# A change to a kernel

A Trainium2 kernel in Tile for eight cores. Each change is traced through the code before it is run; then its result is given, and at the end why.

## The inputs

From the reference program:

~~~python
kernel_name = 'mk_macaron_d1_jaxref_r4_f91575'
~~~

The reference program's inputs, by name, type and shape, before any split over the cores:

~~~text
L0_attn_x: bfloat16 [8, 1024, 256]
L0_attn_W_kv: bfloat16 [256, 64]
L0_attn_g_kv: bfloat16 [64]
L0_attn_W_kdec: bfloat16 [64, 256]
L0_attn_W_vdec: bfloat16 [64, 256]
L0_attn_W_q: bfloat16 [256, 128]
L0_attn_W_qdec: bfloat16 [128, 256]
L0_attn_W_krope: bfloat16 [256, 512]
L0_attn_W_qrope: bfloat16 [128, 512]
L0_attn_W_o: bfloat16 [256, 256]
L0_ffn_W: bfloat16 [256, 256]
L0_ffn_b: bfloat16 [256]
L0_ffn_R: bfloat16 [8, 256]
L0_ffn_A: bfloat16 [8, 16, 256]
L0_ffn_B: bfloat16 [8, 256, 16]
~~~

## The kernel

This version passes the check below.

~~~python
import numpy as np
import concourse.bass as bass
from concourse import mybir
ACT = mybir.ActivationFunctionType
ALU = mybir.AluOpType
AX = mybir.AxisListType
F32 = mybir.dt.float32
BF = mybir.dt.bfloat16
T = 1024
D = 256
NH = 16
NT = 8
QB = 256
NB = 4
E = 8
SCALE = 1.0 / float(np.sqrt(48.0))
GROUPS = [list(range(8))]
def input_shard_spec():
    return {"L0_attn_x": (("core_a", "core_b", "hbm"), None, None)}
def _table():
    inv = 1.0 / 10000.0 ** (np.arange(0, 32, 2, dtype=np.float32) / 32)
    fr = np.outer(np.arange(T, dtype=np.float32), inv)
    tab = np.concatenate([np.cos(fr), np.cos(fr), -np.sin(fr), np.sin(fr)], -1)
    return np.ascontiguousarray(
        tab.reshape(NT, 128, 64).transpose(1, 0, 2).reshape(128, NT * 64)
    ).astype(np.float32)
def kernel(tc, ins, outs):
    nc = tc.nc
    PE, V, S, G, SP = nc.tensor, nc.vector, nc.scalar, nc.gpsimd, nc.sync
    out = outs[0]
    x = ins["L0_attn_x"]
    g = {k.replace("L0_attn_", "").replace("L0_ffn_", "f"): v for k, v in ins.items()}
    S.preload_act_table_set("natural_log_exp_and_others")
    tab_d = nc.inline_tensor(_table(), name="rope_tab")
    tb_d = nc.inline_tensor(
        np.tile(-4e-6 * np.arange(8, dtype=np.float32), (128, 1)), name="tb_tab"
    )
    from contextlib import ExitStack
    with ExitStack() as es:
        cpool = es.enter_context(tc.sbuf_pool(name="const", bufs=1))
        wpool = es.enter_context(tc.sbuf_pool(name="work", bufs=3))
        ppool = es.enter_context(tc.sbuf_pool(name="probs", bufs=6))
        ps_s = es.enter_context(tc.psum_pool(name="ps_s", bufs=2))
        ps_a = es.enter_context(tc.psum_pool(name="ps_a", bufs=1))
        ps_m = es.enter_context(tc.psum_pool(name="ps_m", bufs=3))
        def ct(shape, dt, name):
            return cpool.tile(shape, dt, name=name)
        def wt(shape, dt, name):
            return wpool.tile(shape, dt, name=name, tag=name)
        def mbank(dt):
            return ps_m.tile([128, 512 if dt == F32 else 1024], dt, name="m", tag="m")
        ident = ct([128, 128], BF, "ident")
        G.memset(ident[:], 1.0)
        G.affine_select(
            ident[:], ident[:], pattern=[[1, 128]], compare_op=ALU.is_equal,
            fill=0.0, base=0, channel_multiplier=-1,
        )
        x_sb = ct([128, NT, D], BF, "x_sb")
        def load_x(b, eng):
            eng.dma_start(
                out=x_sb[:, 2 * b : 2 * b + 2, :],
                in_=x[0, b * QB : (b + 1) * QB, :].rearrange("(t p) d -> p t d", p=128),
            )
        load_x(0, SP)
        w_ld = ct([128, 2, 256], BF, "w_ld")
        SP.dma_start(out=w_ld[:], in_=g["fW"].rearrange("(c p) d -> p c d", p=128))
        a_ld = ct([128, 256], BF, "a_ld")
        SP.dma_start(out=a_ld[:], in_=g["fA"].rearrange("e r d -> (e r) d"))
        r_ld = ct([8, 256], BF, "r_ld")
        SP.dma_start(out=r_ld[:], in_=g["fR"][:, :])
        tb = ct([128, 8], F32, "tb")
        G.dma_start(out=tb[:], in_=tb_d[:])
        b_ld = ct([128, 2, E, 16], BF, "b_ld")
        for c in range(2):
            SP.dma_start(
                out=b_ld[:, c, :, :],
                in_=g["fB"][:, c * 128 : (c + 1) * 128, :].rearrange("e p r -> p e r"),
            )
        load_x(1, G)
        bias_row = ct([128, 512], BF, "bias_row")
        V.memset(bias_row[:], 0.0)
        SP.dma_start(out=bias_row[0:1, 0:256], in_=g["fb"].rearrange("(o d) -> o d", o=1))
        SP.dma_start(out=bias_row[0:1, 256:512], in_=g["fb"].rearrange("(o d) -> o d", o=1))
        wq = ct([128, 2, 128], BF, "wq")
        SP.dma_start(out=wq[:], in_=g["W_q"].rearrange("(c p) d -> p c d", p=128))
        wkv = ct([128, 2, 64], BF, "wkv")
        SP.dma_start(out=wkv[:], in_=g["W_kv"].rearrange("(c p) d -> p c d", p=128))
        gkv = ct([64, 1], BF, "gkv")
        G.dma_start(out=gkv[:], in_=g["g_kv"].rearrange("(p o) -> p o", o=1))
        wkd_l = ct([64, 512], BF, "wkd_l")
        G.dma_start(out=wkd_l[:, 0:256], in_=g["W_kdec"][:, :])
        G.dma_start(out=wkd_l[:, 256:512], in_=g["W_vdec"][:, :])
        wkr = ct([128, 2, 512], BF, "wkr")
        SP.dma_start(out=wkr[:], in_=g["W_krope"].rearrange("(c p) d -> p c d", p=128))
        tab = ct([128, NT, 64], F32, "tab")
        SP.dma_start(out=tab[:].rearrange("p t d -> p (t d)"), in_=tab_d[:])
        wqr = ct([128, 512], BF, "wqr")
        G.dma_start(out=wqr[:], in_=g["W_qrope"][:, :])
        wqd = ct([128, 256], BF, "wqd")
        G.dma_start(out=wqd[:], in_=g["W_qdec"][:, :])
        load_x(2, SP)
        load_x(3, SP)
        wo_l = ct([128, 2, 256], BF, "wo_l")
        SP.dma_start(out=wo_l[:], in_=g["W_o"].rearrange("(c p) o -> p c o", p=128))
        ones_row = ct([128, 128], BF, "ones_row")
        V.memset(ones_row[:], 0.0)
        V.memset(ones_row[0:1, :], 0.5)
        eps5 = ct([128, 1], F32, "eps5")
        V.memset(eps5[:], 1e-5)
        eps6 = ct([128, 1], F32, "eps6")
        V.memset(eps6[:], 1e-6)
        x1 = ct([128, NT, D], BF, "x1")
        qP = ct([128, 8, T], BF, "qP")
        kP = ct([128, 8, T], BF, "kP")
        vaug = ct([128, NT, 2, 2, 4, 32], BF, "vaug")
        G.memset(vaug[:, :, :, 0, :, 16:32], 0.0)
        G.memset(vaug[:, :, :, 1, :, 0:16], 0.0)
        dones = ct([128, 2, 32], BF, "dones")
        G.memset(dones[:], 0.0)
        G.memset(dones[:, 0, 0:16], 1.0)
        G.memset(dones[:, 1, 16:32], 1.0)
        zer = ct([128, 512], BF, "zer")
        V.memset(zer[:], 0.0)
        tms = {}
        for nm in "kq":
            for par in range(2):
                t_ = ct([128, 16, 64], BF, f"tm{nm}{par}")
                G.memset(t_[:, :, 48:64], 0.0)
                tms[nm, par] = t_
        kvs = []
        for par in range(2):
            t_ = ct([128, 2, 128], BF, f"kvn{par}")
            G.memset(t_[:, :, 64:128], 0.0)
            kvs.append(t_)
        gkvf = ct([64, 1], F32, "gkvf")
        G.tensor_copy(gkvf[:], gkv[:])
        kvT = ct([128, T], BF, "kvT")
        qcT = ct([128, T], BF, "qcT")
        wcat = ct([128, 2, 392], BF, "wcat")
        bT = ct([128, 256], BF, "bT")
        wkd = ct([128, 512], BF, "wkd")
        V.memset(wkd[64:128, :], 0.0)
        wo = ct([128, 2, 256], BF, "wo")
        def prep_w():
            pts = []
            for c in range(2):
                pt = mbank(BF)
                pts.append(pt)
                for oc in range(2):
                    PE.transpose(
                        pt[:, oc * 128 : oc * 128 + 128],
                        w_ld[:, oc, c * 128 : c * 128 + 128],
                        ident[:],
                    )
                PE.transpose(pt[:, 256:384], a_ld[:, c * 128 : c * 128 + 128], ident[:])
                PE.transpose(
                    pt[:, 384:392], r_ld[:, c * 128 : c * 128 + 128], ident[0:8, 0:8]
                )
            yield 0.6
            for c in range(2):
                S.copy(wcat[:, c, 256:392], pts[c][:, 256:392])
            for c in range(2):
                S.mul(wcat[:, c, 0:256], pts[c][:, 0:256], 0.5)
            yield 0.1
        def prep_b():
            pt = mbank(BF)
            for oc in range(2):
                PE.transpose(
                    pt[:, oc * 128 : oc * 128 + 128],
                    b_ld[:, oc, :, :].rearrange("p e r -> p (e r)"),
                    ident[:],
                )
            yield 0.5
            S.mul(bT[:], pt[:, 0:256], 0.5)
            yield 0.1
        def prep_kd():
            S.mul(wkd[0:64, :], wkd_l[:], gkvf[:])
            yield 0.1
        def prep_o():
            perm = ct([128, 128], BF, "perm")
            G.tensor_copy(
                perm[:].rearrange("p (j o d) -> p j o d", j=4, o=2),
                ident[:].rearrange("p (o j d) -> p j o d", j=4, o=2),
            )
            yield 1.0
            po = mbank(F32)
            for c in range(2):
                PE.matmul(
                    po[:, c * 256 : c * 256 + 256], perm[:], wo_l[:, c, :],
                    start=True, stop=True,
                )
            yield 0.8
            V.tensor_copy(wo[:].rearrange("p c o -> p (c o)"), po[:])
            yield 0.1
        def _ix(b, t):
            if isinstance(t, slice):
                return slice(2 * b + t.start, 2 * b + t.stop)
            return 2 * b + t
        def layernorm(xin, res):
            mv = wt([128, 2, 2], F32, "mv")
            sts = [wt([128, 6], F32, f"st{t}") for t in range(2)]
            for t in range(2):
                V.bn_stats(sts[t][:], xin(t))
            for t in range(2):
                V.bn_aggr(mv[:, t, :], sts[t][:])
            yield 1.0
            rs = wt([128, 2], F32, "rs")
            S.activation(rs[:], mv[:, :, 1], ACT.Ln, bias=eps5[:])
            S.activation(rs[:], rs[:], ACT.Exp, scale=-0.5)
            yield 0.6
            xn = wt([128, 2, D], BF, "xn")
            for t in range(2):
                V.tensor_scalar(
                    xn[:, t, :], xin(t), mv[:, t, 0:1], rs[:, t : t + 1],
                    op0=ALU.subtract, op1=ALU.mult,
                )
            yield 0.6
            pt = mbank(BF)
            ptv = pt[:, 0:512].rearrange("p (t c k) -> p t c k", t=2, c=2)
            for t in range(2):
                for c in range(2):
                    PE.transpose(
                        ptv[:, t, c, :], xn[:, t, c * 128 : c * 128 + 128], ident[:]
                    )
            yield 0.6
            xt = wt([128, 2, 2, 128], BF, "xt")
            V.tensor_copy(xt[:], ptv)
            res.append(xt)
            yield 0.45
        def ffn(xin, dst):
            res = []
            yield from layernorm(xin, res)
            xt = res[0]
            pa = mbank(F32)
            hl = pa[:, 0:272].rearrange("p (t c) -> p t c", t=2)
            pgt = pa[:, 272:400].bitcast(BF).rearrange("p (t k) -> p t k", t=2)
            for t in range(2):
                for c in range(2):
                    PE.matmul(
                        hl[:, t, :], xt[:, t, c, :], wcat[:, c, 256:392],
                        start=(c == 0), stop=(c == 1),
                    )
            py = mbank(F32)
            PE.matmul(py[:], ones_row[:], bias_row[:], start=True, stop=False)
            for t in range(2):
                for c in range(2):
                    PE.matmul(
                        py[:, t * 256 : t * 256 + 256], xt[:, t, c, :], wcat[:, c, 0:256],
                        start=False, stop=False,
                    )
            yield 0.6
            lg = wt([128, 2, E], F32, "lg")
            m8 = wt([128, 2, E], F32, "m8")
            V.tensor_tensor(
                lg[:], hl[:, :, 128:136], tb[:].unsqueeze(1).to_broadcast([128, 2, E]),
                op=ALU.add,
            )
            yield 0.2
            for t in range(2):
                V.max(m8[:, t, :], lg[:, t, :])
            yield 0.25
            d = wt([128, 2, E], F32, "d")
            V.tensor_tensor(
                d[:], lg[:], m8[:, :, 0:1].to_broadcast([128, 2, E]), op=ALU.subtract
            )
            msk = wt([128, 2, E], F32, "msk")
            V.tensor_tensor(
                msk[:], lg[:], m8[:, :, 1:2].to_broadcast([128, 2, E]), op=ALU.is_ge
            )
            yield 0.25
            e = wt([128, 2, E], F32, "e")
            S.activation(e[:], d[:], ACT.Exp)
            yield 0.3
            em = wt([128, 2, E], F32, "em")
            V.tensor_tensor(em[:], e[:], msk[:], op=ALU.mult)
            ss = wt([128, 2], F32, "ss")
            V.reduce_sum(ss[:], e[:], axis=AX.X)
            yield 0.2
            s2 = wt([128, 2], F32, "s2")
            V.reduce_sum(s2[:], em[:], axis=AX.X)
            yield 0.2
            V.scalar_tensor_tensor(s2[:], ss[:], 1e-6, s2[:], op0=ALU.mult, op1=ALU.add)
            yield 0.2
            r = wt([128, 2], F32, "r")
            V.reciprocal(r[:], s2[:])
            yield 0.2
            gh = wt([128, 2, 128], BF, "gh")
            for t in range(2):
                V.scalar_tensor_tensor(
                    gh[:, t, :].rearrange("p (e r) -> p e r", e=E),
                    hl[:, t, 0:128].rearrange("p (e r) -> p e r", e=E),
                    r[:, t : t + 1],
                    em[:, t, :].unsqueeze(2).to_broadcast([128, E, 16]),
                    op0=ALU.mult, op1=ALU.mult,
                )
            yield 0.6
            for t in range(2):
                PE.transpose(pgt[:, t, :], gh[:, t, :], ident[:])
            yield 0.45
            ghT = wt([128, 2, 128], BF, "ghT")
            V.tensor_copy(ghT[:], pgt)
            yield 0.35
            for t in range(2):
                PE.matmul(
                    py[:, t * 256 : t * 256 + 256], ghT[:, t, :], bT[:],
                    start=False, stop=(t == 1),
                )
            yield 0.6
            V.tensor_tensor(
                dst, xin(slice(0, 2)), py[:].rearrange("p (t d) -> p t d", t=2), op=ALU.add
            )
            yield 0.8
        def rope(b, t, nm, xt):
            early = b < 2
            tt = 2 * b + t
            ts = slice(tt * 128, tt * 128 + 128)
            dstP = kP if nm == "k" else qP
            cosb = tab[:, tt, 0:32].unsqueeze(1).to_broadcast([128, 16, 32])
            sinb = (
                tab[:, tt, 32:64]
                .rearrange("p (s d) -> p s d", s=2)
                .unsqueeze(1)
                .to_broadcast([128, 16, 2, 16])
            )
            cp = S.copy if early else V.tensor_copy
            tm = tms[nm, tt % 2]
            raw = mbank(F32)
            if nm == "k":
                for c in range(2):
                    PE.matmul(
                        raw[:], xt[:, t, c, :], wkr[:, c, :],
                        start=(c == 0), stop=(c == 1),
                    )
            else:
                PE.matmul(raw[:], qcT[:, ts], wqr[:], start=True, stop=True)
            yield 0.6
            m1 = wt([128, 512], BF, "m1")
            m2 = wt([128, 512], BF, "m2")
            if early:
                rw = wt([128, 512], BF, "rw")
                S.copy(rw[:], raw[:])
                yield 0.65
            else:
                rw = raw
            V.tensor_tensor(
                m1[:].rearrange("p (h d) -> p h d", d=32),
                rw[:].rearrange("p (h d) -> p h d", d=32),
                cosb, op=ALU.mult,
            )
            V.tensor_tensor(
                m2[:].rearrange("p (h s d) -> p h s d", s=2, d=16),
                rw[:].rearrange("p (h s d) -> p h s d", s=2, d=16)[:, :, ::-1, :],
                sinb, op=ALU.mult,
            )
            pc = mbank(F32)
            if nm == "k":
                PE.matmul(pc[:], kvT[:, ts], wkd[:], start=True, stop=True)
            else:
                PE.matmul(pc[:, 0:256], qcT[:, ts], wqd[:], start=True, stop=True)
            yield 1.3
            (V if early else G).tensor_tensor(
                tm[:, :, 0:32],
                m1[:].rearrange("p (h d) -> p h d", d=32),
                m2[:].rearrange("p (h d) -> p h d", d=32),
                op=ALU.add,
            )
            cp(tm[:, :, 32:48], pc[:, 0:256].rearrange("p (h d) -> p h d", d=16))
            if nm == "k":
                for o in range(2):
                    cp(
                        vaug[:, tt, :, o, :, 16 * o : 16 * o + 16],
                        pc[:, 256:512].rearrange(
                            "p (G o j d) -> p o G j d", G=2, o=2, j=4
                        )[:, o],
                    )
            yield (0.6 if early else 1.3)
            pt = mbank(BF)
            ptv = pt[:].rearrange("p (x k) -> p x k", x=8)
            for p in range(8):
                PE.transpose(
                    ptv[:, p, :],
                    tm[:, 2 * p : 2 * p + 2, :].rearrange("p a e -> p (a e)"),
                    ident[:],
                )
            yield 0.9
            (S.copy if early and nm == "k" else V.tensor_copy)(dstP[:, :, ts], ptv)
            yield 0.8
        def proj(b):
            early = b < 2
            gapr = 1.3 if early else 2.0
            t0 = b * QB
            tok = slice(t0, t0 + QB)
            res = []
            yield from layernorm(lambda t: x1[:, _ix(b, t), :], res)
            xt = res[0]
            xtv = xt[:].rearrange("p t c k -> p c t k")
            pq = mbank(F32)
            pk = pq[:, 256:384].rearrange("p (t k) -> p t k", t=2)
            pkt = pq[:, 384:512].bitcast(BF).rearrange("p (t k) -> p t k", t=2)
            for t in range(2):
                for c in range(2):
                    PE.matmul(
                        pk[:, t, :], xt[:, t, c, :], wkv[:, c, :],
                        start=(c == 0), stop=(c == 1),
                    )
            for c in range(2):
                PE.matmul(
                    pq[:, 0:256].rearrange("p (t k) -> p t k", t=2), wq[:, c, :], xtv[:, c],
                    start=(c == 0), stop=(c == 1),
                )
            yield 0.9
            kmv = wt([128, 2, 2], F32, "kmv")
            sts = [wt([128, 6], F32, f"kst{t}") for t in range(2)]
            (S.copy if early else V.tensor_copy)(qcT[:, tok], pq[:, 0:256])
            for t in range(2):
                V.bn_stats(sts[t][:], pk[:, t, :])
            for t in range(2):
                V.bn_aggr(kmv[:, t, :], sts[t][:])
            for t in range(2):
                spawn(f"rq{b}{t}", rope(b, t, "q", xt), 0.6 + gapr * t)
                spawn(f"rk{b}{t}", rope(b, t, "k", xt), 0.6 + gapr * (2 + t))
            yield 0.6
            ms = wt([128, 2], F32, "ms")
            V.tensor_tensor(ms[:], kmv[:, :, 0], kmv[:, :, 0], op=ALU.mult)
            yield 0.2
            V.tensor_tensor(ms[:], ms[:], kmv[:, :, 1], op=ALU.add)
            yield 0.2
            S.activation(ms[:], ms[:], ACT.Ln, bias=eps6[:])
            S.activation(ms[:], ms[:], ACT.Exp, scale=-0.5)
            yield 0.6
            kvn = kvs[b % 2]
            for t in range(2):
                V.tensor_scalar_mul(kvn[:, t, 0:64], pk[:, t, :], ms[:, t : t + 1])
            yield 0.5
            for t in range(2):
                PE.transpose(pkt[:, t, :], kvn[:, t, :], ident[:])
            yield 0.45
            V.tensor_copy(kvT[:, tok], pkt.rearrange("p t k -> p (t k)"))
            yield 0.3
        LAG = 3
        def attention(b, res):
            att = wt([128, 2, QB], BF, "att")
            res.append(att)
            pend = []
            def av(G_, o, kb, q0, prv, acc, last):
                if o == 0 and kb == 0:
                    for j in range(4):
                        PE.matmul(
                            acc[32 * j : 32 * j + 32, :], zer[:, 0:32], zer[:],
                            start=True, stop=False, tile_position=(0, 32 * j),
                        )
                for isnum in (True, False):
                    for j in range(4):
                        c0 = q0 if isnum else QB + q0
                        PE.matmul(
                            acc[32 * j : 32 * j + 32, c0 : c0 + QB - q0],
                            vaug[:, kb, G_, o, j, :] if isnum else dones[:, o, :],
                            prv[:, j % 2, j // 2, :],
                            start=False,
                            stop=(o == 1 and kb == 2 * b + 1 and not isnum),
                            tile_position=(0, 32 * j),
                        )
                if last:
                    spawn(f"nrm{b}{G_}", normalise(G_, acc), 0.4)
            def normalise(G_, acc):
                numb = wt([128, QB], BF, "numb")
                V.tensor_copy(numb[:], acc[:, 0:QB])
                lden = wt([128, QB], F32, "lden")
                S.activation(lden[:], acc[:, QB : 2 * QB], ACT.Ln)
                rec = wt([128, QB], BF, "rec")
                S.activation(rec[:], lden[:], ACT.Exp, scale=-1.0)
                yield 1.0
                V.tensor_tensor(att[:, G_, :], numb[:], rec[:], op=ALU.mult)
                yield 0.4
            for G_ in range(2):
                acc = ps_a.tile([128, 2 * QB], F32, name="acc", tag="acc")
                for o in range(2):
                    for kb in range(2 * b + 2):
                        q0 = 128 if kb == 2 * b + 1 else 0
                        w = QB - q0
                        sc = ps_s.tile([128, 2, 512], F32, name="s", tag="s")
                        pr = ppool.tile([128, 2, 512], BF, name="pr", tag="pr")
                        scv = sc[:, :, 0 : 2 * w].rearrange("p a (m q) -> p a m q", m=2)
                        prv = pr[:, :, 0 : 2 * w].rearrange("p a (m q) -> p a m q", m=2)
                        for m in range(2):
                            p = 4 * G_ + 2 * o + m
                            for a in range(2):
                                PE.matmul(
                                    scv[:, a, m, :],
                                    kP[64 * a : 64 * a + 64, p, kb * 128 : kb * 128 + 128],
                                    qP[64 * a : 64 * a + 64, p, b * QB + q0 : (b + 1) * QB],
                                    start=True, stop=True,
                                )
                        S.activation(prv, scv, ACT.Exp, scale=SCALE)
                        if kb >= 2 * b:
                            mv = prv[:, :, :, 0:128]
                            G.affine_select(
                                mv, mv, pattern=[[0, 2], [0, 2], [1, 128]],
                                compare_op=ALU.is_ge, fill=0.0, base=0,
                                channel_multiplier=-1,
                            )
                        pend.append((G_, o, kb, q0, prv, acc, o == 1 and kb == 2 * b + 1))
                        if len(pend) > LAG:
                            av(*pend.pop(0))
                        yield 0.93 if q0 == 0 else 0.5
            while pend:
                av(*pend.pop(0))
                yield 0.35
        stages = [ct([128, 8, 2, D], BF, f"stage{b}") for b in range(NB)]
        cc = es.enter_context(
            tc.collective(replica_groups=GROUPS, shared_outs=[s[:] for s in stages], sems=NB)
        )
        def post(b, res):
            att = res[0]
            x2 = wt([128, 2, D], BF, "x2")
            po = mbank(F32)
            for t in range(2):
                for G_ in range(2):
                    PE.matmul(
                        po[:, t * 256 : t * 256 + 256],
                        att[:, G_, t * 128 : t * 128 + 128], wo[:, G_, :],
                        start=(G_ == 0), stop=(G_ == 1),
                    )
            yield 0.8
            V.tensor_tensor(
                x2[:], x1[:, 2 * b : 2 * b + 2, :],
                po[:].rearrange("p (t d) -> p t d", t=2), op=ALU.add,
            )
            yield 0.75
            ob = ct([128, 2, D], BF, f"ob{b}")
            yield from ffn(lambda t: x2[:, t, :], ob[:])
            inc = cc.remote_dma_broadcast_einops(
                stages[b][:], ob[:], remote_sem=cc.sems[b], repeat="R p t d -> S p R t d"
            )
            cc.wait_inc(cc.sems[b], inc, acquire=[stages[b][:]])
            for t in range(2):
                SP.dma_start(
                    out=out[:, b * QB + t * 128 : b * QB + (t + 1) * 128, :].rearrange(
                        "r p d -> p r d"
                    ),
                    in_=stages[b][:, :, t, :],
                )
            yield 0.1
        def pre(b):
            yield from ffn(
                lambda t: x_sb[:, _ix(b, t), :], x1[:, 2 * b : 2 * b + 2, :]
            )
            yield from proj(b)
        live, done, now, seq = [], {}, [0.0], [0]
        def spawn(name, gen, delay, stretch=1.0):
            seq[0] += 1
            live.append([now[0] + delay, seq[0], name, gen, stretch])
        waiting = []
        def after(name, gen, prereq, delay=0.0, stretch=1.0):
            waiting.append((name, gen, prereq, delay, stretch))
        def run():
            while live or waiting:
                for w_ in list(waiting):
                    name, gen, prereq, delay, stretch = w_
                    if all(p in done for p in prereq):
                        waiting.remove(w_)
                        seq[0] += 1
                        t_ = max([done[p] for p in prereq] + [0.0]) + delay
                        live.append([t_, seq[0], name, gen, stretch])
                live.sort(key=lambda e_: (e_[0], e_[1]))
                ent = live[0]
                now[0] = ent[0]
                lat = next(ent[3], None)
                if lat is None:
                    live.remove(ent)
                    done[ent[2]] = ent[0]
                else:
                    ent[0] += lat * ent[4]
        ropes = lambda b: [f"rq{b}0", f"rq{b}1", f"rk{b}0", f"rk{b}1"]
        nrm = lambda b: [f"a{b}", f"nrm{b}0", f"nrm{b}1"]
        res = [[] for _ in range(NB)]
        with tc.manual_schedule():
            spawn("p0", pre(0), 2.3)
            spawn("pw", prep_w(), 3.0)
            spawn("pb", prep_b(), 6.0)
            spawn("pk", prep_kd(), 7.0)
            spawn("p1", pre(1), 5.5, 1.4)
            spawn("po", prep_o(), 24.0)
            after("a0", attention(0, res[0]), ropes(0))
            after("a1", attention(1, res[1]), ["a0"] + ropes(1))
            after("p2", pre(2), ropes(1), -2.0, 1.0)
            after("a2", attention(2, res[2]), ["a1"] + ropes(2))
            after("p3", pre(3), ["a1"] + ropes(2), 0.0, 1.0)
            after("a3", attention(3, res[3]), ["a2"] + ropes(3))
            after("o0", post(0, res[0]), nrm(0) + ["a2"], 0.5, 1.3)
            after("o1", post(1, res[1]), nrm(1) + ["a2"], 6.0, 1.3)
            after("o2", post(2, res[2]), nrm(2) + ["a2"], 12.0, 1.3)
            after("o3", post(3, res[3]), nrm(3))
            run()
~~~

## The check

Each version is built for the chip and then run in the instruction-level simulator with its race detector on. The run must end, and the outputs must be finite and agree with the reference within bounds. A version can fail by a data race, a semaphore race, a deadlock, NaN or inf, wrong values, a read of memory that it has not written, or a refusal by the build. The simulator fills memory that was never written with NaN and refuses most reads of bytes that still belong to an earlier tile. Tile gives a tile its slot at its first write; tiles of one tag take their slots in the order in which the code first writes them, while other ready work may be reordered; a deadlock over slots is found when the kernel is built.

## Change 1, to the kernel above

~~~diff
--- before.py
+++ after.py
@@ -1,3 +1,4 @@
+import ml_dtypes
 import numpy as np
 import concourse.bass as bass
 from concourse import mybir
@@ -23,7 +24,7 @@
     tab = np.concatenate([np.cos(fr), np.cos(fr), -np.sin(fr), np.sin(fr)], -1)
     return np.ascontiguousarray(
         tab.reshape(NT, 128, 64).transpose(1, 0, 2).reshape(128, NT * 64)
-    ).astype(np.float32)
+    ).astype(ml_dtypes.bfloat16)
 def kernel(tc, ins, outs):
     nc = tc.nc
     PE, V, S, G, SP = nc.tensor, nc.vector, nc.scalar, nc.gpsimd, nc.sync
@@ -72,7 +73,7 @@
         G.dma_start(out=tb[:], in_=tb_d[:])
         b_ld = ct([128, 2, E, 16], BF, "b_ld")
         for c in range(2):
-            SP.dma_start(
+            S.dma_start(
                 out=b_ld[:, c, :, :],
                 in_=g["fB"][:, c * 128 : (c + 1) * 128, :].rearrange("e p r -> p e r"),
             )
@@ -92,7 +93,7 @@
         G.dma_start(out=wkd_l[:, 256:512], in_=g["W_vdec"][:, :])
         wkr = ct([128, 2, 512], BF, "wkr")
         SP.dma_start(out=wkr[:], in_=g["W_krope"].rearrange("(c p) d -> p c d", p=128))
-        tab = ct([128, NT, 64], F32, "tab")
+        tab = ct([128, NT, 64], BF, "tab")
         SP.dma_start(out=tab[:].rearrange("p t d -> p (t d)"), in_=tab_d[:])
         wqr = ct([128, 512], BF, "wqr")
         G.dma_start(out=wqr[:], in_=g["W_qrope"][:, :])
@@ -136,6 +137,13 @@
         G.tensor_copy(gkvf[:], gkv[:])
         kvT = ct([128, T], BF, "kvT")
         qcT = ct([128, T], BF, "qcT")
+        banks = [3]
+        def need(n=1):
+            while banks[0] < n:
+                yield 0.1
+            banks[0] -= n
+        def free():
+            banks[0] += 1
         wcat = ct([128, 2, 392], BF, "wcat")
         bT = ct([128, 256], BF, "bT")
         wkd = ct([128, 512], BF, "wkd")
@@ -143,6 +151,7 @@
         wo = ct([128, 2, 256], BF, "wo")
         def prep_w():
             pts = []
+            yield from need(2)
             for c in range(2):
                 pt = mbank(BF)
                 pts.append(pt)
@@ -161,8 +170,10 @@
                 S.copy(wcat[:, c, 256:392], pts[c][:, 256:392])
             for c in range(2):
                 S.mul(wcat[:, c, 0:256], pts[c][:, 0:256], 0.5)
+                free()
             yield 0.1
         def prep_b():
+            yield from need()
             pt = mbank(BF)
             for oc in range(2):
                 PE.transpose(
@@ -172,6 +183,7 @@
                 )
             yield 0.5
             S.mul(bT[:], pt[:, 0:256], 0.5)
+            free()
             yield 0.1
         def prep_kd():
             S.mul(wkd[0:64, :], wkd_l[:], gkvf[:])
@@ -183,6 +195,7 @@
                 ident[:].rearrange("p (o j d) -> p j o d", j=4, o=2),
             )
             yield 1.0
+            yield from need()
             po = mbank(F32)
             for c in range(2):
                 PE.matmul(
@@ -191,6 +204,7 @@
                 )
             yield 0.8
             V.tensor_copy(wo[:].rearrange("p c o -> p (c o)"), po[:])
+            free()
             yield 0.1
         def _ix(b, t):
             if isinstance(t, slice):
@@ -215,6 +229,7 @@
                     op0=ALU.subtract, op1=ALU.mult,
                 )
             yield 0.6
+            yield from need()
             pt = mbank(BF)
             ptv = pt[:, 0:512].rearrange("p (t c k) -> p t c k", t=2, c=2)
             for t in range(2):
@@ -225,12 +240,14 @@
             yield 0.6
             xt = wt([128, 2, 2, 128], BF, "xt")
             V.tensor_copy(xt[:], ptv)
+            free()
             res.append(xt)
             yield 0.45
         def ffn(xin, dst):
             res = []
             yield from layernorm(xin, res)
             xt = res[0]
+            yield from need()
             pa = mbank(F32)
             hl = pa[:, 0:272].rearrange("p (t c) -> p t c", t=2)
             pgt = pa[:, 272:400].bitcast(BF).rearrange("p (t k) -> p t k", t=2)
@@ -239,14 +256,6 @@
                     PE.matmul(
                         hl[:, t, :], xt[:, t, c, :], wcat[:, c, 256:392],
                         start=(c == 0), stop=(c == 1),
-                    )
-            py = mbank(F32)
-            PE.matmul(py[:], ones_row[:], bias_row[:], start=True, stop=False)
-            for t in range(2):
-                for c in range(2):
-                    PE.matmul(
-                        py[:, t * 256 : t * 256 + 256], xt[:, t, c, :], wcat[:, c, 0:256],
-                        start=False, stop=False,
                     )
             yield 0.6
             lg = wt([128, 2, E], F32, "lg")
@@ -293,12 +302,22 @@
                     em[:, t, :].unsqueeze(2).to_broadcast([128, E, 16]),
                     op0=ALU.mult, op1=ALU.mult,
                 )
-            yield 0.6
+            yield from need()
+            py = mbank(F32)
+            PE.matmul(py[:], ones_row[:], bias_row[:], start=True, stop=False)
+            for t in range(2):
+                for c in range(2):
+                    PE.matmul(
+                        py[:, t * 256 : t * 256 + 256], xt[:, t, c, :], wcat[:, c, 0:256],
+                        start=False, stop=False,
+                    )
+            yield 0.5
             for t in range(2):
                 PE.transpose(pgt[:, t, :], gh[:, t, :], ident[:])
             yield 0.45
             ghT = wt([128, 2, 128], BF, "ghT")
             V.tensor_copy(ghT[:], pgt)
+            free()
             yield 0.35
             for t in range(2):
                 PE.matmul(
@@ -309,6 +328,7 @@
             V.tensor_tensor(
                 dst, xin(slice(0, 2)), py[:].rearrange("p (t d) -> p t d", t=2), op=ALU.add
             )
+            free()
             yield 0.8
         def rope(b, t, nm, xt):
             early = b < 2
@@ -324,6 +344,7 @@
             )
             cp = S.copy if early else V.tensor_copy
             tm = tms[nm, tt % 2]
+            yield from need()
             raw = mbank(F32)
             if nm == "k":
                 for c in range(2):
@@ -339,6 +360,7 @@
             if early:
                 rw = wt([128, 512], BF, "rw")
                 S.copy(rw[:], raw[:])
+                free()
                 yield 0.65
             else:
                 rw = raw
@@ -352,6 +374,9 @@
                 rw[:].rearrange("p (h s d) -> p h s d", s=2, d=16)[:, :, ::-1, :],
                 sinb, op=ALU.mult,
             )
+            if not early:
+                free()
+            yield from need()
             pc = mbank(F32)
             if nm == "k":
                 PE.matmul(pc[:], kvT[:, ts], wkd[:], start=True, stop=True)
@@ -373,7 +398,9 @@
                             "p (G o j d) -> p o G j d", G=2, o=2, j=4
                         )[:, o],
                     )
+            free()
             yield (0.6 if early else 1.3)
+            yield from need()
             pt = mbank(BF)
             ptv = pt[:].rearrange("p (x k) -> p x k", x=8)
             for p in range(8):
@@ -384,6 +411,7 @@
                 )
             yield 0.9
             (S.copy if early and nm == "k" else V.tensor_copy)(dstP[:, :, ts], ptv)
+            free()
             yield 0.8
         def proj(b):
             early = b < 2
@@ -394,6 +422,7 @@
             yield from layernorm(lambda t: x1[:, _ix(b, t), :], res)
             xt = res[0]
             xtv = xt[:].rearrange("p t c k -> p c t k")
+            yield from need()
             pq = mbank(F32)
             pk = pq[:, 256:384].rearrange("p (t k) -> p t k", t=2)
             pkt = pq[:, 384:512].bitcast(BF).rearrange("p (t k) -> p t k", t=2)
@@ -436,6 +465,7 @@
                 PE.transpose(pkt[:, t, :], kvn[:, t, :], ident[:])
             yield 0.45
             V.tensor_copy(kvT[:, tok], pkt.rearrange("p t k -> p (t k)"))
+            free()
             yield 0.3
         LAG = 3
         def attention(b, res):
@@ -513,6 +543,7 @@
         def post(b, res):
             att = res[0]
             x2 = wt([128, 2, D], BF, "x2")
+            yield from need()
             po = mbank(F32)
             for t in range(2):
                 for G_ in range(2):
@@ -526,6 +557,7 @@
                 x2[:], x1[:, 2 * b : 2 * b + 2, :],
                 po[:].rearrange("p (t d) -> p t d", t=2), op=ALU.add,
             )
+            free()
             yield 0.75
             ob = ct([128, 2, D], BF, f"ob{b}")
             yield from ffn(lambda t: x2[:, t, :], ob[:])
@@ -569,6 +601,7 @@
                 if lat is None:
                     live.remove(ent)
                     done[ent[2]] = ent[0]
+                    print("VT", ent[2], round(ent[0], 1))
                 else:
                     ent[0] += lat * ent[4]
         ropes = lambda b: [f"rq{b}0", f"rq{b}1", f"rk{b}0", f"rk{b}1"]
@@ -577,15 +610,15 @@
         with tc.manual_schedule():
             spawn("p0", pre(0), 2.3)
             spawn("pw", prep_w(), 3.0)
-            spawn("pb", prep_b(), 6.0)
+            spawn("pb", prep_b(), 5.2)
             spawn("pk", prep_kd(), 7.0)
             spawn("p1", pre(1), 5.5, 1.4)
             spawn("po", prep_o(), 24.0)
             after("a0", attention(0, res[0]), ropes(0))
             after("a1", attention(1, res[1]), ["a0"] + ropes(1))
-            after("p2", pre(2), ropes(1), -2.0, 1.0)
+            after("p2", pre(2), ropes(0), -1.0, 1.5)
             after("a2", attention(2, res[2]), ["a1"] + ropes(2))
-            after("p3", pre(3), ["a1"] + ropes(2), 0.0, 1.0)
+            after("p3", pre(3), ["a1"] + ropes(2), -2.0, 1.3)
             after("a3", attention(3, res[3]), ["a2"] + ropes(3))
             after("o0", post(0, res[0]), nrm(0) + ["a2"], 0.5, 1.3)
             after("o1", post(1, res[1]), nrm(1) + ["a2"], 6.0, 1.3)
~~~

### Trace

**Step 1. The diff in order.**
- `import ml_dtypes`; `_table()` returns bfloat16; `tab` becomes `ct([128, NT, 64], BF, "tab")`, loaded by the same SP DMA.
- The two `b_ld` loads move from `SP` to `S`.
- `banks = [3]`, `need` and `free` are trace-time counters for tag "m" in `ps_m` (bufs=3).
- `prep_w`, `prep_b`, `prep_o`, `layernorm`, `ffn`, `rope`, `proj` and `post` gain `need`/`free`.
- In `ffn`, `py` and its five matmuls move behind the write of `gh`; `yield 0.6` becomes `yield 0.5`.
- `run` prints finish times.
- `pb` starts at 5.2; `p2` follows `ropes(0)` at -1.0 with stretch 1.5; `p3` has -2.0 and stretch 1.3.

**Step 2. The bf16 table.** Is a DMA cast created? `tab_d` is bfloat16 and `tab` is BF, so the SP transfer is plain. Row size is 512 × 2 = 1024 bytes on both sides. The readers are `V.tensor_tensor` with `cosb`, `sinb`, and `rw` in bf16 SBUF or fp32 PSUM. Only one input is PSUM, so the operands are legal. Rounding cos and sin costs at most about 2^-9 relative, while m1, m2, tm, qP and kP are already bf16. The error is of the same size as the existing noise. A flipped second expert in the post ffn is a small residual risk. Whether `inline_tensor` takes this dtype is not printed; nothing shown forbids it.

**Step 3. `S.dma_start` for `b_ld`.** The Trainium skill's DMA page puts plain loads on SP or ACT, so this is legal. The writes cover c = 0 and 1 before `prep_b` transposes `b_ld[:, oc]` at trace time 5.2. The name is unchanged and Tile adds the wait.

**Step 4. Is every `free()` behind the bank's last use?** `prep_w`: both wcat[256:392] copies precede, and each `S.mul` precedes its `free`. `layernorm`: after the xt copy. `pa`: the last uses are `hl` in gh and `pgt` in `V.tensor_copy(ghT[:], pgt)`; `free` follows. `py`: after the dst add. Early `raw`: after `S.copy(rw...)`, and m1, m2 read `rw`. Late `raw`: after m2. `pc`: after the vaug copies. `pq`: after kvT, and pk was read by `kvn` earlier. `po`: after its add or copy. Each take has one give; `prep_w` takes 2 and gives 2.

**Step 5. Can the polling loop spin for ever at build?** Only `ffn` asks for a bank while holding one (`pa`, then `py`). Three ffns holding `pa` at once would be needed, or other holders that never release. `proj` releases `pq` without asking again, and `rope` releases `raw` before asking for `pc`.
First trip: pw at 3.0 takes 2 and returns them at 3.6. p0 takes pt at 4.5 and returns it at 5.1. pb takes one at 5.2. p0 takes pa at 5.55, pb returns at 5.7, and p0 takes py at 7.95 with one bank left.
p1 takes pt at 8.58, and p0 returns pa at 8.9. p1 has pa at 10.05; p0's proj has pt at 12.85; p1 takes py at 13.41 (zero left); p0 returns pt at 13.45 and takes pq at 13.9; p1 returns pa at 14.74. Progress holds.

**Step 6. Middle trips.** p0's ropes start at 15.4, 16.7, 18.0 and 19.3; the count touches 0 several times, with a release soon after. rk01 ends near 24.15. p2 then enters at 23.15 and a0 at 24.15.
p1 spawns its ropes at 23.0, starting 23.6, 24.9, 26.2 and 27.5. `po` asks at 25.0, obtains a bank around 25.5 and returns it near 26.4. rk10 waits from 26.2 to about 26.4. p2 gets pt near 26.6 and pa near 28.2. Only p2 is in ffn then, so its py at about 31.8 comes.

**Step 7. Last trips.** p2's ropes run about 42.7 to 53.6; p3 starts about 51.6; a2 ends about 75. o0 takes pa near 82, o1 near 88, o2 near 94, and o3 only after a3, near 108. Each holds pa alone for about 3.1 before asking for py, so three ffns never meet. The loop ends.

**Step 8. Deadlock of the issued order.** A tile is first written only when the counter shows a bank whose accesses are all already traced, so the awaited release lies earlier in every queue. Would strict rotation break this? pq at 13.9 would then wait for p1's pa, whose transposes come at 14.11. The parent has the same crossing (pq about 14.0, pgt at 14.25), and Tile's allocator takes a slot from a free pool, so the freed bank is taken.

**Step 9. Longer-lived SBUF tiles.** xt in `ffn` now lives until py. Order: p0 ffn (5.1), p1 ffn (9.42), p0 proj (13.45), p1 proj (21.1), p2 ffn (27.5). By 27.5 the first three are finished and rk11's raw is just issued at 27.5, so at most two are live against bufs=3. Could m1 pile up while ropes wait for pc? In the tightest stretch rk10 writes m1 at 27.65 and ends at 28.95, and rk11 writes at 28.75: two live, three slots.

**Step 10. Order of reads after writes.** wcat is written at 3.6 and read at 5.55; bT at 5.7, read near 9.25. kvT after the spawn takes 2.55 × stretch without any `need`: p1 3.57 against a read no earlier than 4.45; p2 3.83 against 5.2. wkd is written at 7.0, before 16.65. `tm[q,0]`: rq00 transposes at 18.55, and tt=2 writes at 26.15. kvs[0] is reused by p2 after 42. p2 reads x_sb parts loaded earlier in program order.

**Step 11. Moved py group.** `start=True` by the bias covers all 512 columns of one bank; four matmuls and then two from ghT add with `start=False`. pgt goes to the other bank, pa, after hl's last read in gh. The Trainium skill's PSUM page makes first_mm clear only its own bank, so nothing open is lost.

**Step 12. Weighing.** No fault was met. The riskiest new access is the py allocation taken while pa is held; it closes with `free()` after `V.tensor_copy(ghT[:], pgt)` and the staggered ffns. Remaining doubts are bf16 rounding and dtype handling of the inline table. The forecast is a pass.

Verdict before the run: it passes the check (chance of passing: 83 in 100).

### Result

The version passed the check.

## Why change 1 passed

A near version deadlocked:

~~~text
concourse.bass_interp.DeadlockException: Deadlock detected!
Tile m_693 (needed by I-694, InstMatmult from kernel.py::381) is waiting for a slot of tag 'm' (without tag= or offset=, a tile's tag is its name) of pool 'ps_m' (bufs=3); all of that tag's slots are held by m_658, m_682, m_687.
If the tiles on a line above must be live at the same time, raise bufs= for their tag or give some of them another tag.
Core 0, ins I-695, InstMatmult from kernel.py::381 deadlocked waiting for instruction I-694, InstMatmult from kernel.py::381 to start in instruction I-695
[cut]
~~~

From that version to this one (the hunks that bear on the fault; 7 others are left out):

~~~diff
--- before.py
+++ after.py
@@ -138,4 +138,11 @@
         kvT = ct([128, T], BF, "kvT")
         qcT = ct([128, T], BF, "qcT")
+        banks = [3]
+        def need(n=1):
+            while banks[0] < n:
+                yield 0.1
+            banks[0] -= n
+        def free():
+            banks[0] += 1
         wcat = ct([128, 2, 392], BF, "wcat")
         bT = ct([128, 256], BF, "bT")
@@ -217,4 +230,5 @@
                 )
             yield 0.6
+            yield from need()
             pt = mbank(BF)
             ptv = pt[:, 0:512].rearrange("p (t c k) -> p t c k", t=2, c=2)
@@ -227,4 +241,5 @@
             xt = wt([128, 2, 2, 128], BF, "xt")
             V.tensor_copy(xt[:], ptv)
+            free()
             res.append(xt)
             yield 0.45
@@ -233,4 +248,5 @@
             yield from layernorm(xin, res)
             xt = res[0]
+            yield from need()
             pa = mbank(F32)
             hl = pa[:, 0:272].rearrange("p (t c) -> p t c", t=2)
@@ -241,12 +257,4 @@
                         hl[:, t, :], xt[:, t, c, :], wcat[:, c, 256:392],
                         start=(c == 0), stop=(c == 1),
-                    )
-            py = mbank(F32)
-            PE.matmul(py[:], ones_row[:], bias_row[:], start=True, stop=False)
-            for t in range(2):
-                for c in range(2):
-                    PE.matmul(
-                        py[:, t * 256 : t * 256 + 256], xt[:, t, c, :], wcat[:, c, 0:256],
-                        start=False, stop=False,
                     )
             yield 0.6
@@ -295,5 +303,14 @@
                     op0=ALU.mult, op1=ALU.mult,
                 )
-            yield 0.6
+            yield from need()
+            py = mbank(F32)
+            PE.matmul(py[:], ones_row[:], bias_row[:], start=True, stop=False)
+            for t in range(2):
+                for c in range(2):
+                    PE.matmul(
+                        py[:, t * 256 : t * 256 + 256], xt[:, t, c, :], wcat[:, c, 0:256],
+                        start=False, stop=False,
+                    )
+            yield 0.5
             for t in range(2):
                 PE.transpose(pgt[:, t, :], gh[:, t, :], ident[:])
@@ -301,4 +318,5 @@
             ghT = wt([128, 2, 128], BF, "ghT")
             V.tensor_copy(ghT[:], pgt)
+            free()
             yield 0.35
             for t in range(2):
@@ -311,4 +329,5 @@
                 dst, xin(slice(0, 2)), py[:].rearrange("p (t d) -> p t d", t=2), op=ALU.add
             )
+            free()
             yield 0.8
         def rope(b, t, nm, xt):
@@ -326,4 +345,5 @@
             cp = S.copy if early else V.tensor_copy
             tm = tms[nm, tt % 2]
+            yield from need()
             raw = mbank(F32)
             if nm == "k":
@@ -341,4 +361,5 @@
                 rw = wt([128, 512], BF, "rw")
                 S.copy(rw[:], raw[:])
+                free()
                 yield 0.65
             else:
@@ -354,4 +375,7 @@
                 sinb, op=ALU.mult,
             )
+            if not early:
+                free()
+            yield from need()
             pc = mbank(F32)
             if nm == "k":
@@ -375,5 +399,7 @@
                         )[:, o],
                     )
+            free()
             yield (0.6 if early else 1.3)
+            yield from need()
             pt = mbank(BF)
             ptv = pt[:].rearrange("p (x k) -> p x k", x=8)
@@ -386,4 +412,5 @@
             yield 0.9
             (S.copy if early and nm == "k" else V.tensor_copy)(dstP[:, :, ts], ptv)
+            free()
             yield 0.8
         def proj(b):
@@ -396,4 +423,5 @@
             xt = res[0]
             xtv = xt[:].rearrange("p t c k -> p c t k")
+            yield from need()
             pq = mbank(F32)
             pk = pq[:, 256:384].rearrange("p (t k) -> p t k", t=2)
@@ -438,4 +466,5 @@
             yield 0.45
             V.tensor_copy(kvT[:, tok], pkt.rearrange("p t k -> p (t k)"))
+            free()
             yield 0.3
         LAG = 3
~~~

The easiest place to break was tag "m": `ps_m` has `bufs=3`, and an `ffn` holds `pa` and then also needs `py`.

The near version kept its bank order by delays alone and died there. The message says m_693 waits for a slot of 'm', with all three held by m_658, m_682 and m_687, and that I-695 waits for I-694 to start. Both are matmuls of one source line. Likely the holders' remaining TensorE work was queued behind I-694; the message does not say which generators held the banks.

Two edits prevent this. `while banks[0] < n:` / `yield 0.1` holds back a tile's first write until a `free()` has been traced. Each `free()` follows the last use of its bank, so the accesses that release a slot stand earlier in every queue than the new tile's first write. `py` is also taken only after `gh` is written, so an `ffn` holds two banks for a shorter time.

The poll itself could spin for ever only if every bank were held by someone asking for another. Only `ffn` asks while holding one, and its requests are staggered.

The deciding rule, three slots per tag and a waiter stuck until one is released, comes from the message and the code. The older start times, without the counter, carried the first passing kernel.

On a chip. No chip run of this version is shown, and a pass in the simulator leaves that open.

The trace in hindsight. Right outcome, by the right cause: steps 4, 5 and 8 decided it, matching each take with a give and putting the give before the next first write.

Some numbers of step 7 are off. Its "o1 near 88" should be about 87.4, and its "o2 near 94" should be about 94.9: nrm21 ends near 76.7, later than a2 at about 75.2, so o2 starts near 88.7. "Each holds pa alone for about 3.1" fails for o3, which runs without stretch and holds it alone for 2.4. The conclusion stands, since o1 holds `pa` alone from about 87.4 for 3.1 and returns it near 91.8.

Step 10 sets `wkd` against 16.65, but that is rq00's `pc`, which reads `wqd`; `wkd` is first read by rk00 near 19.25, so the order holds all the same.

Step 8 answers strict rotation with the free pool and the parent's crossing; it rests on the builder's allocator, not on printed kernel lines.

The pass settles, for the simulator, the two doubts of step 12: bf16 rounding of the table and the inline tensor's dtype.

To carry over. When hand-scheduled generators share a small PSUM tag, match each bank's take with a give traced after its last use, and list who asks for a second bank while holding one. Then replay the start times to see that those holders never occupy all slots at once.
